# A change to a kernel

A Trainium2 kernel in raw Bass. Each change is traced through the code before it is run; then its result is given, and at the end why.

## The inputs

From the reference program:

~~~python
kernel_name = 'mk_conv_seq_d1_conv_nchw256_r4_849ad8'
_drawn_inputs = setup_inputs
def setup_inputs(seed: int=0):
    np.random.seed(seed)
    _w = jnp.asarray
    def _rec_inputs():
        import jax
        import jax.numpy as jnp
        _gk = jax.random.key(seed)
        x = -0.0003957 + 1 * jax.random.normal(jax.random.fold_in(_gk, 1), (16, 64, 56, 56), jnp.float32)
        return x
    x = _rec_inputs()
    def _L0_conv_setup():
        import jax, jax.numpy as jnp
        import numpy as np
        EPS = 1e-05
        CG_GROUPS = 4
        CG_ALPHA = 2.0
        def conv3x3(x, w, stride=1):
            return jax.lax.conv_general_dilated(x, w, window_strides=(stride, stride), padding=((1, 1), (1, 1)), dimension_numbers=('NCHW', 'OIHW', 'NCHW'))
        def qconv_cg(x, w, theta):
            cin = x.shape[1]
            base = cin // CG_GROUPS
            yp = conv3x3(x[:, :base], w[:, :base])
            yr = conv3x3(x[:, base:], w[:, base:])
            d = jax.nn.sigmoid(CG_ALPHA * (yp - theta[None, :, None, None]))
            return yp + d * yr
        def bn(x, gamma, beta, mean, var):
            inv = gamma * jax.lax.rsqrt(var + EPS)
            return x * inv[None, :, None, None] + (beta - mean * inv)[None, :, None, None]
        key = jax.random.key(seed)
        k0, k1, k2 = jax.random.split(key, 3)
        C = 64
        x = jax.random.normal(k0, (16, C, 56, 56), jnp.float32)
        scale = 1.0 / np.sqrt(C * 9)
        w_a = jax.random.normal(k1, (C, C, 3, 3), jnp.float32) * scale
        w_b = jax.random.normal(k2, (C, C, 3, 3), jnp.float32) * scale
        z = jnp.zeros((C,), jnp.float32)
        o = jnp.ones((C,), jnp.float32)
        return dict(x=x, w_a=w_a, theta_a=z, gamma_a=o, beta_a=z, mean_a=z, var_a=o, w_b=w_b, theta_b=z, gamma_b=o, beta_b=z, mean_b=z, var_b=o)
    _L0_conv_all = _L0_conv_setup()
    _L0_conv_in = {k: v for k, v in _L0_conv_all.items() if k in ('w_a', 'theta_a', 'gamma_a', 'beta_a', 'mean_a', 'var_a', 'w_b', 'theta_b', 'gamma_b', 'beta_b', 'mean_b', 'var_b')}
    del _L0_conv_all
    return {'x': x, 'L0_conv_w_a': _L0_conv_in['w_a'], 'L0_conv_theta_a': _L0_conv_in['theta_a'], 'L0_conv_gamma_a': _L0_conv_in['gamma_a'], 'L0_conv_beta_a': _L0_conv_in['beta_a'], 'L0_conv_mean_a': _L0_conv_in['mean_a'], 'L0_conv_var_a': _L0_conv_in['var_a'], 'L0_conv_w_b': _L0_conv_in['w_b'], 'L0_conv_theta_b': _L0_conv_in['theta_b'], 'L0_conv_gamma_b': _L0_conv_in['gamma_b'], 'L0_conv_beta_b': _L0_conv_in['beta_b'], 'L0_conv_mean_b': _L0_conv_in['mean_b'], 'L0_conv_var_b': _L0_conv_in['var_b']}
def setup_inputs(seed=0):
    import zlib
    import numpy as np
    out = dict(_drawn_inputs(seed))
    spreads = {'L0_conv_theta_a': (0.0, 0.428),
     'L0_conv_gamma_a': (1.0, 0.2),
     'L0_conv_beta_a': (0.0, 0.1),
     'L0_conv_mean_a': (0.0, 0.1),
     'L0_conv_var_a': (1.0, 0.2),
     'L0_conv_theta_b': (0.0, 0.352),
     'L0_conv_gamma_b': (1.0, 0.2),
     'L0_conv_beta_b': (0.0, 0.1),
     'L0_conv_mean_b': (0.0, 0.1),
     'L0_conv_var_b': (1.0, 0.2)}
    factors = {}
    for name, (base, spread) in spreads.items():
        noise = np.random.default_rng([zlib.crc32(name.encode()), seed]).standard_normal(out[name].shape)
        drawn = base * np.exp(spread * noise) if base else spread * noise
        out[name] = jnp.asarray(drawn.astype(out[name].dtype))
    for name, factor in factors.items():
        out[name] = (out[name] * factor).astype(out[name].dtype)
    return out
~~~

## The kernel

This version passes the check below. Parts that the changes do not touch are left out, as marked.

~~~python
from contextlib import ExitStack
import concourse.bass as bass
from concourse import mybir
ALU = mybir.AluOpType
ACT = mybir.ActivationFunctionType
F32 = mybir.dt.float32
F32R = mybir.dt.float32r
P = 128
EPS = 1e-5
ALPHA = 2.0
GROUPS = 4
TAPS = 3
BANK = 512
GR = 16
ROWS = 2 * GR
BLK, BLK_B = 8, 9
SHORT, SHORT_PAIRS = 7, 2
YR_BANKS, YP_BANKS = 5, 3
TURNS = ((0, 1, 2, 3), (0, 3, 2, 1), (1, 0, 3, 2), (2, 1, 0, 3))
ROUND = len(TURNS)
OFFSET = (2, 0, 6, 12)
EARLY = 3
SMALL, WARM, BRIDGE = 2, 7, 1
WARM_BANK = 4
XH_IMGS, X_IMGS, H_IMGS, MIX, Z_RING, OUT_RING = 4, 5, 4, 4, 4, 4
MARGIN = 8
SOON = 4
def gated_conv_pair_kernel(nc, x, w_a, theta_a, gamma_a, beta_a, mean_a, var_a,
                           w_b, theta_b, gamma_b, beta_b, mean_b, var_b, out):
    B, C, H, W = x.shape
    assert C == GROUPS * GR and GROUPS * ROWS == P and B % 2 == 0
    SLOTS = H // 2
    XS = SLOTS + 1
    PITCH = W + 1
    HALF = BLK // 2
    HRING = H_IMGS * SLOTS
    EDGE = BLK
    assert BLK_B * PITCH - 1 <= BANK and SLOTS == 3 * BLK + HALF == 3 * BLK_B + 1 and B % EDGE == 0
    a_slots = []
    for pair in range(B // 2):
        size = SHORT if pair < SHORT_PAIRS else BLK
        for img in (2 * pair, 2 * pair + 1):
            a_slots += [[(img, t, size)] for t in range(0, SLOTS - size + 1, size)]
# ... lines 44 to 46 left out
    NA = len(a_slots)
    a_of = {(img, t): n for n, parts in enumerate(a_slots) for img, first, k in parts
            for t in range(first, first + k)}
    NB, NE = 3 * B, B // EDGE
# ... lines 51 to 56 left out
    def b_slots(n):
        return n // 3, 1 + n % 3 * BLK_B, BLK_B
    def a_needed(blk):
        kind, n = blk
        if kind == "e":
            return a_of[(n + 1) * EDGE - 1, SLOTS - 1] + 1
        img, s0, k = b_slots(n)
        return max(a_of[img, t] for t in range(s0 - 1, s0 + k)) + 1
# ... lines 65 to 72 left out
    TOTAL = len(order)
    assert TOTAL % ROUND == 0
    AHEAD = sum(kind == "a" for kind, n in order[:2 * ROUND])
    def turn(g, b):
        return TURNS[g].index(b % ROUND)
    def visited(g, visit):
        return visit // ROUND * ROUND + TURNS[g][visit % ROUND]
    def visits(g, b):
        return b // ROUND * ROUND + turn(g, b) + 1
    def bank_groups(b):
        return sorted(range(1, GROUPS), key=lambda g: turn(g, b) * 18 + OFFSET[g])
    def group_before(g, b):
        if g == 0 or g == bank_groups(b)[0]:
            return None
        return bank_groups(b)[bank_groups(b).index(g) - 1]
    def slots_of(blk):
        kind, n = blk
        return BLK_B if kind == "b" else EDGE if kind == "e" else sum(k for img, t, k in a_slots[n])
    def leading(blk):
        return 1 - slots_of(blk) % 2
    second_of = {blk: n for n, blk in enumerate(second)}
    def residual_done(img):
        return second_of["b", 3 * img + 2] + 1
    IN_BANK = (TOTAL - 3, TOTAL - 2)
    BY_TWO = len(second) - 2
# ... lines 98 to 101 left out
        last = XS if t + k + HALF >= SLOTS else t + k + 1
        chunks.append((img, t + 1 if t else 0, last) if len(parts) == 1 else None)
    def chunks_needed(n):
        return sum(c is not None for c in chunks[:n + 1])
    with ExitStack() as ctx:
        def sb(name, shape, dt=F32):
            return ctx.enter_context(nc.sbuf_tensor(name, shape, dt))
        def sem(name):
            return ctx.enter_context(nc.semaphore(name))
# ... lines 111 to 114 left out
        h_lo = sb("h_lo", [P, 1 + HRING * PITCH + 1], F32R)
# ... lines 116 to 118 left out
        EDGE_COLS = 1 + EDGE * PITCH + 1
        NAT, PAD = C * TAPS * TAPS, (TAPS + 1) * TAPS * C * 2
        HALF_NAT = GR * TAPS * TAPS
        AT_B = NAT + PAD
        AT_T = AT_B + 5 * HALF_NAT
        early = sb("early", [P, AT_T + 2 * TAPS * P])
        w_nat_a = early[0:C, 0:NAT]
        w_pad = early[0:C, NAT:AT_B].rearrange("o (r b i q) -> o r b i q", r=TAPS + 1, b=TAPS, q=2)
        zeros_b = early[:, AT_B:AT_T].rearrange("p (z n) -> p z n", n=HALF_NAT)[:, 0:5:2]
        w_nat_b = early[:, AT_B:AT_T].rearrange("p (z n) -> p z n", n=HALF_NAT)[:, 1:5:2]
# ... lines 129 to 131 left out
        x_edge = early[:, 0:EDGE * W]
        w_hi = [sb(f"w_hi{k}", [P, 2 * TAPS, P], F32R) for k in range(2)]
        w_lo = [sb(f"w_lo{k}", [P, 2 * TAPS, P], F32R) for k in range(2)]
        w_edge_hi = sb("w_edge_hi", [P, 2 * TAPS, P], F32R)
        w_edge_lo = sb("w_edge_lo", [P, 2 * TAPS, P], F32R)
# ... lines 137 to 151 left out
        psum_flat = ctx.enter_context(nc.psum_tensor("acc", [P, 8 * BANK], F32))
        psum = psum_flat[:].rearrange("p (b n) -> p b n", n=BANK)
        w_landed = [sem(f"w_landed{c}") for c in "ab"]
        prm_landed = sem("prm_landed")
        ident_ready = sem("ident_ready")
        wpad_ready = sem("wpad_ready")
        wpad_odd_ready = sem("wpad_odd_ready")
        wzeros_ready = sem("wzeros_ready")
        wbt_ready = sem("wbt_ready")
        zeros_ready = sem("zeros_ready")
        warm_done = sem("warm_done")
        wt_ready = sem("wt_ready")
        whi_ready = sem("whi_ready")
        wlo_ready = sem("wlo_ready")
        prmdup_ready = sem("prmdup_ready")
        prmT_ready = sem("prmT_ready")
        rvar_ready = sem("rvar_ready")
        rstd0_ready = sem("rstd0_ready")
        prm_chain = sem("prm_chain")
        consts_ready = sem("consts_ready")
        xpads_zero = sem("xpads_zero")
        xcols_zero = sem("xcols_zero")
        probe_zero = sem("probe_zero")
        zlast_ready = sem("zlast_ready")
        hpads_zero = sem("hpads_zero")
        x_first = [sem(f"x_first{n}") for n in range(2)]
        x_second = sem("x_second")
        x_landed = [sem(f"x_landed{n}") for n in range(X_IMGS)]
        xhi0_ready = sem("xhi0_ready")
# ... lines 181 to 198 left out
        def slots(tile, t, k):
            return tile[:, 1 + t * PITCH:1 + (t + k) * PITCH].rearrange("p (s w) -> p s w", w=PITCH)
        def rows_of(bank, blk):
            first, k = bank * BANK, slots_of(blk)
            if leading(blk):
                at = psum_flat[:, first:first + k * PITCH]
            elif bank:
                at = psum_flat[:, first - 1:first - 1 + k * PITCH]
            else:
                return psum_flat[:, 0:k * PITCH].rearrange("p (s w) -> p s w", w=PITCH)[:, :, :W]
            return at.rearrange("p (s w) -> p s w", w=PITCH)[:, :, 1:]
        def filter_rows(zeros_first, r, dx):
            three = zeros_first.rearrange("o (z i a b) -> o i z a b", z=3, a=TAPS, b=TAPS)
            if r == 0:
                return three[:, :, 0:2, 0, dx]
            if r == TAPS:
                return three[:, :, 1:3, TAPS - 1, dx]
            return three[:, :, 1, r - 1:r + 1, dx]
        def yr_rows(b):
            return rows_of(b % YR_BANKS, order[b])
        def yp_rows(b):
            return rows_of(YR_BANKS + b % YP_BANKS, order[b])
        def mixed(b):
            return mix[:, b % MIX, 0:slots_of(order[b]) * W]
        def mix_rows(b):
            return mixed(b).rearrange("p (s w) -> p s w", w=W)
        def z_of(n):
            return z[:, n % Z_RING, 0:slots_of(("a", n)) * W]
        z_last = z[:, NA % Z_RING, 0:EDGE * W]
        def out_of(m):
            return rows_out[:, m % OUT_RING, 0:slots_of(second[m]) * W]
        def in_middle(tile, n):
            parts = a_slots[n]
            img, s, k = parts[0]
            t = (img % H_IMGS) * SLOTS + s
            if len(parts) == 1:
                return slots(tile, t, k)[:, :, 1:1 + W]
            pair = slots(tile, (img % H_IMGS) * SLOTS, 2 * SLOTS).rearrange("p (i s) w -> p i s w", i=2)
            return pair[:, :, s:s + k, 1:1 + W]
        def as_block(tile, n):
            if len(a_slots[n]) == 1:
                return tile.rearrange("p (s w) -> p s w", w=W)
            return tile.rearrange("p (i s w) -> p i s w", i=2, w=W)
        def x_chunk(n):
            img, s0, s1 = chunks[n]
            t = (img % X_IMGS) * XS
            return x32[:, t + s0:t + s1, :]
        def split_chunk(tile, n):
            img, s0, s1 = chunks[n]
            return slots(tile[:, img % XH_IMGS], s0, s1 - s0)[:, :, 1:1 + W]
        def natural_a(rows):
            return w_nat_a.rearrange("o (i a b) -> o a b i", a=TAPS, b=TAPS)[:, rows]
        def edges_kept(eng, n):
            img, t, k = a_slots[n][0]
            img += len(a_slots[n]) - 1
            if n in edge_sources and img >= H_IMGS:
                kept = a_of[img - H_IMGS, t if t == 0 else SLOTS - 1]
                eng.wait_ge(edges_ready, 2 * (edge_sources.index(kept) + 1))
# ... lines 257 to 259 left out
        def rows_at(tile, slot0, dram, img, q, s0, s1):
            if q == 0:
                lo, hi, back = max(s0, 1), s1, 1
            else:
                lo, hi, back = s0, min(s1, SLOTS), 0
            return tile[q:P:2, slot0 + lo:slot0 + hi, :], dram[img, 1 - q, :, lo - back:hi - back, :]
        def load_x(eng, img, s0, s1, done, parities=(0, 1)):
            for q in parities:
                to, src = rows_at(x32, (img % X_IMGS) * XS, x_rows, img, q, s0, s1)
                eng.dma_start(to, src).then_inc(done, 16)
        def store_half(eng, m, q):
            kind, n = second[m]
            if kind == "e":
                to = out[n * EDGE:(n + 1) * EDGE, :, 0 if q else H - 1].rearrange("b c w -> c b w")
            else:
                img, s0, k = b_slots(n)
                to = out_rows[img, 1 - q, :, s0 - 1 + q:s0 - 1 + q + k]
            eng.dma_start(to, rows_out[q:P:2, m % OUT_RING, 0:slots_of(second[m]) * W].rearrange(
                "p (s w) -> p s w", w=W)).then_inc(out_stored[m % OUT_RING], 16)
        @block.sync
        def _(sp):
            def store(m):
                if m == len(second) - 1:
                    sp.wait_ge(last_ready, 1)
                else:
                    sp.wait_ge(out_ready, m + 1)
                for q in range(1 if m >= BY_TWO else 2):
                    store_half(sp, m, q)
            def load_x_edge(n):
                for q, row in ((0, H - 1), (1, 0)):
                    sp.dma_start(x_edge[q:P:2].rearrange("p (b w) -> p b w", w=W),
                                 x[n * EDGE:(n + 1) * EDGE, :, row].rearrange("b c w -> c b w")
                                 ).then_inc(x_edge_landed[n], 16)
            sp.dma_start(w_nat_a, w_a.rearrange("o i a b -> o (i a b)")).then_inc(w_landed[0], 16)
            sp.wait_ge(xpads_zero, 1)
            load_x(sp, 0, 0, SHORT + 1, x_first[0], (0,))
            load_x(sp, 0, SHORT + 1, 2 * SHORT + 1, x_second, (0,))
            load_x(sp, 0, 2 * SHORT + 1, XS, x_landed[0])
            sp.wait_ge(xpads_zero, 2)
            load_x(sp, 1, 0, SHORT + 1, x_first[1])
            load_x(sp, 1, SHORT + 1, XS, x_landed[1])
            for g in range(GROUPS):
                sp.dma_start(w_nat_b[g * ROWS:(g + 1) * ROWS],
                             w_b.rearrange("(h o) (g i) a b -> g o h (i a b)", h=2, g=GROUPS)[g]
                             ).then_inc(w_landed[1], 16)
            load_x(sp, 2, 0, XS, x_landed[2])
            for img in range(3, X_IMGS):
                sp.wait_ge(visit_done[1], 2 * img)
                load_x(sp, img, 0, XS, x_landed[img])
            sp.wait_ge(wt_ready, 2)
            load_x_edge(0)
            for m, (kind, n) in enumerate(second):
                if kind == "b" and n % 3 == 0 and 0 < n and n // 3 - 1 + X_IMGS < B:
                    img = n // 3 - 1
                    sp.wait_ge(zb_ready, residual_done(img))
                    load_x(sp, img + X_IMGS, 0, XS, x_landed[img % X_IMGS])
                if kind == "b" and n == 3 * EDGE + 6:
                    sp.wait_ge(zb_ready, second_of["e", 0] + 1)
                    load_x_edge(1)
                store(m)
            for n in range(OUT_RING):
                sp.wait_ge(out_stored[n], 32 * len(range(n, len(second), OUT_RING)))
        @block.gpsimd
        def _(pool):
            for lo, hi in ((0, P), (P, BANK)):
                nc.gpsimd.memset(h_lo[:, lo:hi].bitcast(F32), 0.0).then_inc(zeros_ready, 1)
            nc.gpsimd.memset(ident[:], 0.0).then_inc(ident_ready, 1)
            pool.wait_ge(ident_ready, 1)
            nc.gpsimd.affine_select(out=ident[:], in_=ident[:], compare_op=ALU.not_equal, fill=1.0,
                                    base=0, pattern=[[-1, C]], channel_multiplier=1
                                    ).then_inc(ident_ready, 1)
            rows = [theta_a, gamma_a, beta_a, mean_a, var_a, theta_b, gamma_b, beta_b, mean_b, var_b]
            for n, v in enumerate(rows):
                pool.dma_start(prm_rows[n:n + 1, :], v.rearrange("(a c) -> a c", a=1)
                               ).then_inc(prm_landed, 16)
            for n, t in enumerate((h_hi, h_lo)):
                if t is h_lo:
                    pool.wait_ge(zeros_ready, 2)
                    pool.wait_ge(warm_done, 1)
                nc.gpsimd.memset(t[:, 0:1].bitcast(F32), 0.0)
                nc.gpsimd.memset(t[:, 1::PITCH].bitcast(F32), 0.0).then_inc(hpads_zero, 2)
            for n, t in enumerate((w_edge_hi, w_edge_lo)):
                nc.gpsimd.memset(t[:].bitcast(F32), 0.0).then_inc(wedge_zero, 1)
                pool.wait_ge(wedge_zero, n + 1)
                pool.wait_ge((whi_ready, wlo_ready)[n], 4)
                for c in range(2):
                    nc.gpsimd.tensor_copy(t[:, c * TAPS:(c + 1) * TAPS, c:P:2],
                                          (w_hi[1], w_lo[1])[n][:, c * TAPS:(c + 1) * TAPS, c:P:2]
                                          ).then_inc(wedge_ready, 1)
            for t in (e_hi, e_lo):
                nc.gpsimd.memset(t[:].bitcast(F32), 0.0).then_inc(ecols_zero, 1)
            pool.wait_ge(ecols_zero, 2)
            for n in edge_sources:
                img, s, k = a_slots[n][0]
                if img == EDGE and s == 0:
                    for g in range(GROUPS):
                        pool.wait_ge(visit_done[g], visits(g, place["e", 0]))
                pair = len(a_slots[n])
                for tile, h, ready in ((e_hi, h_hi, hhi_ready), (e_lo, h_lo, hlo_ready)):
                    pool.wait_ge(ready, (n + 1) * (2 if tile is e_lo else 1))
                    at, to = (SLOTS - 1, tile[:, 0]) if s else (0, tile[:, 1])
                    src = slots(h, (img % H_IMGS) * SLOTS, pair * SLOTS).rearrange("p (i s) w -> p i s w", i=pair)
                    nc.gpsimd.tensor_copy(slots(to, img % EDGE, pair), src[:, :, at]).then_inc(edges_ready, 1)
            m = len(second) - 1
            pool.wait_ge(za_ready, NA + 1)
            pool.wait_ge(x_edge_landed[NE - 1], 32)
            pool.wait_ge(out_stored[m % OUT_RING], 32 * (m // OUT_RING))
            nc.gpsimd.tensor_tensor(out_of(m), z_last, x_edge[:, :], ALU.add).then_inc(zlast_ready, 1)
        @block.tensor
        def _(pe):
            def weights(c, bank):
                pe.wait_ge(wpad_ready, 3 + c)
                pe.wait_ge(wpad_odd_ready, 1 + c)
                for dx in range(TAPS):
                    to = psum[:, bank, dx * P:(dx + 1) * P].rearrange("p (c q) -> p q c", q=2)
                    for mq in range(2):
                        last = pe.transpose(to[:, mq], w_pad[:, 2 * c - mq + 1, dx].rearrange("o i q -> o (i q)"),
                                            ident[:])
                last.then_inc(wt_ready, 1)
            def zeros_product(n):
                return pe.matmul(psum[:, WARM_BANK, 0:n], h_lo[:, 0:P], h_lo[:, 0:n], start=True, stop=True)
            pe.wait_ge(zeros_ready, 1)
            for n in range(SMALL):
                zeros_product(P)
            pe.wait_ge(zeros_ready, 2)
            for n in range(WARM):
                zeros_product(BANK)
            pe.wait_ge(ident_ready, 2)
            for c in range(2):
                weights(c, 6 + c)
            for n in range(BRIDGE):
                mm = zeros_product(P)
            mm.then_inc(warm_done, 1)
            def moving(blk, part, c, dx, g):
                kind, n = blk
                rows = slice(g * ROWS, (g + 1) * ROWS)
                back = 1 - leading(blk)
                if kind == "a":
                    tile = (x_hi, x_lo)[part]
                    parts = a_slots[n]
                    img, s, k = parts[0]
                    at = back + (s + c) * PITCH + dx
                    if len(parts) == 1:
                        return tile[rows, img % XH_IMGS, at:at + k * PITCH - back]
                    return tile[rows, img % XH_IMGS:img % XH_IMGS + 2, at:at + k * PITCH]
                if kind == "e":
                    return (e_hi, e_lo)[part][rows, c, dx:dx + EDGE * PITCH]
                img, s, k = b_slots(n)
                at = back + ((img % H_IMGS) * SLOTS + s - 1 + c) * PITCH + dx
                return (h_hi, h_lo)[part][rows, at:at + k * PITCH - back]
            def sums(bank, blk):
                kind, n = blk
                to = psum[:, bank, 0:slots_of(blk) * PITCH - 1 + leading(blk)]
                if kind == "a" and len(a_slots[n]) == 2:
                    return to.rearrange("p (i w) -> p i w", i=2)
                return to
            UNITS = 2 * TAPS * 3
            SPARE = SHORT * PITCH - 1
            def unit(g, b, u):
                kind, n = blk = order[b]
                hi, lo = {"a": (w_hi[0], w_lo[0]), "b": (w_hi[1], w_lo[1]), "e": (w_edge_hi, w_edge_lo)}[kind]
                kind3, tap = divmod(u, 2 * TAPS)
                part, w = ((0, hi), (0, lo), (1, hi))[kind3]
                c, dx = divmod(tap, TAPS)
                bank = YR_BANKS + b % YP_BANKS if g == 0 else b % YR_BANKS
                alone = g == 0
                return pe.matmul(sums(bank, blk), w[g * ROWS:(g + 1) * ROWS, tap],
                                 moving(blk, part, c, dx, g),
                                 start=(u == 0 and (alone or g == bank_groups(b)[0])),
                                 stop=(u == UNITS - 1 and (alone or g == bank_groups(b)[-1])))
            def begins(g, visit):
                return UNITS * visit + (0 if g == 0 and visit < EARLY else OFFSET[g])
            steps = {}
            for g in (1, 2, 3, 0):
                for visit in range(TOTAL):
                    for u in range(UNITS):
                        steps.setdefault(begins(g, visit) + u, []).append((g, visit, u))
            second_begun = []
            for step in sorted(steps):
                if step == 24:
                    pe.wait_ge(prmdup_ready, 2)
                    pe.transpose(psum[:, 7, 0:10], prm_dup[:].rearrange("n c q -> n (c q)"),
                                 ident[0:10, 0:10]).then_inc(prmT_ready, 1)
                for g in (2, 3):
                    if step < OFFSET[g]:
                        if step == 0:
                            pe.wait_ge(xhi0_ready, 1)
                            pe.wait_ge(whi_ready, 1)
                        pe.matmul(psum[:, g - 1, 0:SPARE], w_hi[0][g * ROWS:(g + 1) * ROWS, 0],
                                  x_hi[g * ROWS:(g + 1) * ROWS, 0, 1:1 + SPARE], start=True, stop=True)
                for g, visit, u in steps[step]:
                    b = visited(g, visit)
                    kind, n = blk = order[b]
                    if u == 0 and g == bank_groups(b)[0]:
                        if kind == "a":
                            if n == 0:
                                pe.wait_ge(xhi0_ready, 1)
                                pe.wait_ge(whi_ready, 1)
                            else:
                                pe.wait_ge(xhi_ready, chunks_needed(n) - 1)
                        else:
                            pe.wait_ge(hhi_ready, a_needed((kind, n)))
                            if (kind, n) == ("b", 0):
                                pe.wait_ge(hpads_zero, 4)
                            if kind == "e":
                                pe.wait_ge(edges_ready, 2 * (edge_sources.index(a_needed(blk) - 1) + 1))
                                pe.wait_ge(wedge_ready, 4)
                        if b >= YR_BANKS:
                            pe.wait_ge(gated_ready, b - YR_BANKS + 1)
                    if b == 0 and g == 1 and u == TAPS:
                        pe.wait_ge(whi_ready, 2)
                    if b == 0 and g == 1 and u in (2 * TAPS, 3 * TAPS):
                        pe.wait_ge(wlo_ready, u // TAPS - 1)
                    if u == 4 * TAPS and g == bank_groups(b)[0]:
                        if kind == "a":
                            pe.wait_ge(xlo_ready, chunks_needed(n))
                        else:
                            pe.wait_ge(hlo_ready, 2 * a_needed((kind, n)))
                    if u == 0 and group_before(g, b):
                        pe.wait_ge(visit_done[group_before(g, b)], visits(group_before(g, b), b))
                    if g == 0 and u == 0 and b >= YP_BANKS:
                        pe.wait_ge(gate_ready, b - YP_BANKS + 1)
                        was, m = order[b - YP_BANKS]
                        if was == "a":
                            pe.wait_ge(za_ready, m + 1)
                        else:
                            pe.wait_ge(zb_ready, second_of[was, m] + 1)
                    if g == 0 and u == 0 and b == 1:
                        pe.wait_ge(wlo_ready, 2)
                    if g == 0 and u == 0 and b == 2:
                        pe.wait_ge(rvar_ready, 1)
                    if u == 0 and b == WARM_BANK and g == bank_groups(b)[0]:
                        pe.wait_ge(warm_done, 1)
                    if kind == "b" and not second_begun:
                        second_begun.append(b)
                        pe.wait_ge(whi_ready, 4)
                        pe.wait_ge(wlo_ready, 4)
                    mm = unit(g, b, u)
                    if u == UNITS - 1:
                        mm.then_inc(visit_done[g], 1)
        @block.scalar
        def _(act):
            def weights_hi(c, bank):
                act.wait_ge(wt_ready, c + 1)
                nc.scalar.activation(w_hi[0][:, c * TAPS:(c + 1) * TAPS].rearrange("p t m -> p (t m)"),
                                     psum[:, bank, 0:TAPS * P], ACT.Copy).then_inc(whi_ready, 1)
            def second_weights_hi(c):
                act.wait_ge(wbt_ready, 4)
                nc.scalar.activation(w_hi[1][:, c * TAPS:(c + 1) * TAPS], w_t[:, c * TAPS:(c + 1) * TAPS], ACT.Copy
                                     ).then_inc(whi_ready, 1)
            def weights_odd():
                act.wait_ge(w_landed[0], 16)
                for row in (0, 2):
                    nc.scalar.activation(w_pad[:, row, :, :, 1], natural_a(row), ACT.Copy).then_inc(wpad_odd_ready, 1)
            def split_hi(n):
                if chunks[n] is None:
                    return
                img, s0, s1 = chunks[n]
                if img == 1 and s0 == 0:
                    act.wait_ge(x_first[1], 32)
                elif img == 0 and s0 == SHORT + 1:
                    act.wait_ge(x_second, 32)
                elif s0 == (2 * SHORT + 1, SHORT + 1, 0)[min(img, 2)]:
                    act.wait_ge(x_landed[img % X_IMGS], 32 * (img // X_IMGS + 1))
                nc.scalar.activation(split_chunk(x_hi, n), x_chunk(n), ACT.Copy).then_inc(xhi_ready, 1)
            act.wait_ge(xpads_zero, 1)
            load_x(nc.scalar, 0, 0, SHORT + 1, x_first[0], (1,))
            load_x(nc.scalar, 0, SHORT + 1, 2 * SHORT + 1, x_second, (1,))
            weights_odd()
            for c in range(2):
                weights_hi(c, 6 + c)
            act.wait_ge(xcols_zero, 1)
            for n in range(1, SOON):
                split_hi(n)
            act.wait_ge(probe_zero, 1)
            nc.scalar.activation(probe[:, 0:1], probe[:, 0:1], ACT.Sqrt)
            act.wait_ge(rvar_ready, 2)
            nc.scalar.activation(rstd0[:], rvar[:], ACT.Sqrt).then_inc(rstd0_ready, 1)
            nc.scalar.activation(probe[:, 1:2], probe[:, 1:2], ACT.Sigmoid)
            for n in range(SOON, AHEAD - 2):
                split_hi(n)
            act.wait_ge(consts_ready, 1)
            def gate(b):
                kind, n = order[b]
                k = 0 if kind == "a" else 1
                act.wait_ge(visit_done[0], visits(0, b))
                if b >= MIX:
                    was, m = order[b - MIX]
                    if was == "a":
                        act.wait_ge(hlo_ready, 2 * (m + 1))
                    else:
                        act.wait_ge(summed_ready, b - MIX + 1)
                nc.scalar.activation(mix_rows(b), yp_rows(b), ACT.Sigmoid, scale=ALPHA,
                                     bias=gate_bias[:, k:k + 1]).then_inc(gate_ready, 1)
                if kind == "a":
                    if n >= Z_RING:
                        act.wait_ge(summed_ready, place["a", n - Z_RING] + 1)
                    nc.scalar.activation(z_of(n).rearrange("p (s w) -> p s w", w=W), yp_rows(b), ACT.Identity,
                                         scale=inv[:, 0:1], bias=shift[:, 0:1]).then_inc(za_ready, 1)
# ... lines 559 to 561 left out
            def finish(b):
                kind, n = order[b]
                act.wait_ge(summed_ready, b + 1)
                if kind == "a":
                    if n == 0:
                        act.wait_ge(hpads_zero, 4)
                    edges_kept(act, n)
                    nc.scalar.activation(in_middle(h_hi, n), as_block(mixed(b), n), ACT.Relu
# ... lines 570 to 573 left out
                if m >= BY_TWO:
                    act.wait_ge(out_ready, m + 1)
                    store_half(nc.scalar, m, 1)
            def split_ahead(first):
                for kind, n in order[first:first + ROUND]:
                    if kind == "a":
                        split_hi(n)
# ... lines 581 to 583 left out
            for first in range(0, TOTAL, ROUND):
                late = first + ROUND == TOTAL
                for b in range(first if first else 2, first + ROUND - late):
                    gate(b)
                if late:
# ... lines 589 to 595 left out
                split_ahead(first + 2 * ROUND)
            act.wait_ge(last_ready, 1)
            store_half(nc.scalar, len(second) - 1, 1)
        @block.vector
        def _(dve):
            def zero_x_pads(lo, hi):
                pads = x32[:, lo * XS:hi * XS].rearrange("p (i s) w -> p i s w", s=XS)
                nc.vector.memset(pads[:, :, 0:XS:XS - 1, :], 0.0).then_inc(xpads_zero, 1)
            zero_x_pads(0, 1)
            zero_x_pads(1, X_IMGS)
            for t in (x_hi, x_lo):
                nc.vector.memset(t[:, :, 0].bitcast(F32), 0.0)
                last = nc.vector.memset(t[:, :, 1::PITCH].bitcast(F32), 0.0)
            last.then_inc(xcols_zero, 1)
            nc.vector.memset(probe[:], 0.0).then_inc(probe_zero, 1)
            for q in range(2):
                nc.vector.memset(w_pad[:, TAPS * q, :, :, q], 0.0).then_inc(wpad_ready, 1)
            nc.vector.memset(zeros_b, 0.0).then_inc(wzeros_ready, 1)
            dve.wait_ge(w_landed[0], 16)
            nc.vector.tensor_copy(w_pad[:, 1], natural_a(slice(0, 2)).rearrange("o a b i -> o b i a")
                                  ).then_inc(wpad_ready, 1)
            nc.vector.tensor_copy(w_pad[:, 2:4, :, :, 0], natural_a(slice(1, 3))).then_inc(wpad_ready, 1)
            def weights_lo(c, bank):
                dve.wait_ge(whi_ready, c + 1)
                part = w_hi[0][:, c * TAPS:(c + 1) * TAPS].rearrange("p t m -> p (t m)")
                nc.vector.tensor_tensor(w_lo[0][:, c * TAPS:(c + 1) * TAPS].rearrange("p t m -> p (t m)"),
                                        psum[:, bank, 0:TAPS * P], part.bitcast(F32),
                                        ALU.subtract).then_inc(wlo_ready, 1)
            def second_weights():
                dve.wait_ge(w_landed[1], 16 * GROUPS)
                dve.wait_ge(wzeros_ready, 1)
                for c in range(2):
                    for mq in range(2):
                        for h in range(2):
                            at = AT_B + 2 * h * HALF_NAT
                            rows = filter_rows(early[:, at:at + 3 * HALF_NAT], 2 * c - mq + 1, slice(0, TAPS))
                            to = w_t[:, c * TAPS:(c + 1) * TAPS].rearrange("p t (o q) -> p t o q", q=2)
                            last = nc.vector.transpose(to[:, :, h * ROWS:(h + 1) * ROWS, mq],
                                                       rows.rearrange("p i q b -> p b i q"))
                    last.then_inc(wbt_ready, 2)
            def second_weights_lo(c):
                dve.wait_ge(whi_ready, 3 + c)
                taps = slice(c * TAPS, (c + 1) * TAPS)
                nc.vector.tensor_tensor(w_lo[1][:, taps], w_t[:, taps], w_hi[1][:, taps].bitcast(F32),
                                        ALU.subtract).then_inc(wlo_ready, 1)
            chain = [0]
            def link(ins):
                chain[0] += 1
                ins.then_inc(prm_chain, 1)
                dve.wait_ge(prm_chain, chain[0])
            def batch_norms():
                dve.wait_ge(prmT_ready, 1)
                nc.vector.tensor_copy(prm[:].rearrange("p k n -> p (k n)"), psum[:, 7, 0:10]
                                      ).then_inc(rvar_ready, 1)
                dve.wait_ge(rvar_ready, 1)
                theta, gamma, beta, mean, var = (prm[:, :, n] for n in range(5))
                link(nc.vector.tensor_scalar(veps[:], var, EPS, None, ALU.add))
                nc.vector.reciprocal(rvar[:], veps[:]).then_inc(rvar_ready, 1)
                dve.wait_ge(rstd0_ready, 1)
                link(nc.vector.tensor_tensor(sq[:], rstd0[:], rstd0[:], ALU.mult))
                link(nc.vector.tensor_tensor(corr[:], sq[:], veps[:], ALU.mult))
# ... lines 657 to 659 left out
                link(nc.vector.tensor_tensor(mi[:], mean, inv[:], ALU.mult))
                link(nc.vector.tensor_tensor(shift[:], beta, mi[:], ALU.subtract))
                nc.vector.tensor_scalar(gate_bias[:], theta, -ALPHA, None, ALU.mult
                                        ).then_inc(consts_ready, 1)
            def split_lo(n):
                if chunks[n] is None:
                    return
                if n:
                    dve.wait_ge(xhi_ready, chunks_needed(n) - 1)
                else:
                    dve.wait_ge(xhi0_ready, 1)
                nc.vector.tensor_tensor(split_chunk(x_lo, n), x_chunk(n), split_chunk(x_hi, n).bitcast(F32),
                                        ALU.subtract).then_inc(xlo_ready, 1)
            dve.wait_ge(x_first[0], 32)
            nc.vector.tensor_copy(split_chunk(x_hi, 0), x_chunk(0)).then_inc(xhi0_ready, 1)
            for c in range(2):
                weights_lo(c, 6 + c)
            for n in range(SOON):
                split_lo(n)
            dve.wait_ge(prm_landed, 160)
            for q in range(2):
                nc.vector.tensor_copy(prm_dup[:, :, q], prm_rows[:]).then_inc(prmdup_ready, 1)
            batch_norms()
            for n in range(SOON, AHEAD - 2):
                split_lo(n)
            for c in range(2):
                split_lo(AHEAD - 2 + c)
            second_weights()
            def gated(b):
                dve.wait_ge(gate_ready, b + 1)
                last = bank_groups(b)[-1]
                dve.wait_ge(visit_done[last], visits(last, b))
                nc.vector.tensor_tensor(mix_rows(b), mix_rows(b), yr_rows(b), ALU.mult).then_inc(gated_ready, 1)
            def row_free(m):
                if m >= OUT_RING:
                    dve.wait_ge(out_stored[m % OUT_RING], 32 * (m // OUT_RING))
            def out_rows_of(m):
                return out_of(m).rearrange("p (s w) -> p s w", w=W)
            def with_input(b):
                kind, n = order[b]
                if kind == "a" or b == TOTAL - 1:
                    return
                m = second_of[kind, n]
                dve.wait_ge(gate_ready, b + 1)
                if b not in IN_BANK:
                    row_free(m)
                if kind == "e":
                    dve.wait_ge(x_edge_landed[n], 32)
                    was = x_edge.rearrange("p (s w) -> p s w", w=W)
                else:
                    img, s, k = b_slots(n)
                    t = (img % X_IMGS) * XS + s
                    was = x32[:, t:t + k, :]
                to = yp_rows(b) if b in IN_BANK else out_rows_of(m)
                nc.vector.scalar_tensor_tensor(to, yp_rows(b), inv[:, 1:2], was, ALU.mult, ALU.add
                                               ).then_inc(zb_ready, 1)
            def summed(b):
                kind, n = order[b]
                dve.wait_ge(gated_ready, b + 1)
                if kind == "a":
                    dve.wait_ge(za_ready, n + 1)
                    nc.vector.scalar_tensor_tensor(mixed(b), mixed(b), inv[:, 0:1], z_of(n), ALU.mult, ALU.add
                                                   ).then_inc(summed_ready, 1)
                else:
                    m = second_of[kind, n]
                    if b == TOTAL - 1:
                        dve.wait_ge(zlast_ready, 1)
                    else:
                        dve.wait_ge(zb_ready, m + 1)
                    if b in IN_BANK:
                        row_free(m)
# ... lines 731 to 735 left out
            def low_parts(b):
                kind, n = order[b]
                if kind != "a":
                    return
                dve.wait_ge(hhi_ready, n + 1)
                edges_kept(dve, n)
                images = len(a_slots[n])
# ... lines 743 to 748 left out
            def split_ahead(first):
                for kind, n in order[first:first + ROUND]:
                    if kind == "a":
                        split_lo(n)
# ... lines 753 to 767 left out
            m = len(second) - 1
            dve.wait_ge(summed_ready, TOTAL)
            nc.vector.tensor_scalar(out_of(m), out_of(m), 0.0, None, ALU.max).then_inc(last_ready, 1)
_PARAMS = [f"L0_conv_{n}_{c}" for c in "ab" for n in ("w", "theta", "gamma", "beta", "mean", "var")]
_INS = ["x"] + _PARAMS
def kernel(**inputs):
# ... lines 774 to 779 left out
    for name in _INS:
        a = _np.ascontiguousarray(inputs[name])
        arrays[f"in_{name}_dram"] = a
        args.append(nc.dram_tensor(f"in_{name}_dram", a.shape, _mybir.dt.from_np(a.dtype), kind="ExternalInput").ap())
    shape = inputs["x"].shape
    args.append(nc.dram_tensor("out_0_dram", shape, _mybir.dt.from_np(_np.dtype("float32")), kind="ExternalOutput").ap())
# ... lines 786 to 789 left out
~~~

## The check

Each version is built for the chip and then run in the instruction-level simulator with its race detector on. The run must end, and the outputs must be finite and agree with the reference within bounds. A version can fail by a data race, a semaphore race, a deadlock, NaN or inf, wrong values, a read of memory that it has not written, or a refusal by the build. The simulator fills memory that was never written with NaN and refuses most reads of bytes that still belong to an earlier tile.

## Change 1, to the kernel above

~~~diff
--- before.py
+++ after.py
@@ -21,7 +21,7 @@
 OFFSET = (2, 0, 6, 12)
 EARLY = 3
 SMALL, WARM, BRIDGE = 2, 7, 1
-WARM_BANK = 4
+WARM_BANK, TAP_BANK = 3, 4
 XH_IMGS, X_IMGS, H_IMGS, MIX, Z_RING, OUT_RING = 4, 5, 4, 4, 4, 4
 MARGIN = 8
 SOON = 4
@@ -161,6 +161,7 @@
         zeros_ready = sem("zeros_ready")
         warm_done = sem("warm_done")
         wt_ready = sem("wt_ready")
+        wtap_ready = sem("wtap_ready")
         whi_ready = sem("whi_ready")
         wlo_ready = sem("wlo_ready")
         prmdup_ready = sem("prmdup_ready")
@@ -293,7 +294,7 @@
             sp.dma_start(w_nat_a, w_a.rearrange("o i a b -> o (i a b)")).then_inc(w_landed[0], 16)
             sp.wait_ge(xpads_zero, 1)
             load_x(sp, 0, 0, SHORT + 1, x_first[0], (0,))
-            load_x(sp, 0, SHORT + 1, 2 * SHORT + 1, x_second, (0,))
+            load_x(sp, 0, SHORT + 1, 2 * SHORT + 1, x_second)
             load_x(sp, 0, 2 * SHORT + 1, XS, x_landed[0])
             sp.wait_ge(xpads_zero, 2)
             load_x(sp, 1, 0, SHORT + 1, x_first[1])
@@ -306,7 +307,7 @@
             for img in range(3, X_IMGS):
                 sp.wait_ge(visit_done[1], 2 * img)
                 load_x(sp, img, 0, XS, x_landed[img])
-            sp.wait_ge(wt_ready, 2)
+            sp.wait_ge(wt_ready, 2 * TAPS)
             load_x_edge(0)
             for m, (kind, n) in enumerate(second):
                 if kind == "b" and n % 3 == 0 and 0 < n and n // 3 - 1 + X_IMGS < B:
@@ -368,14 +369,15 @@
         @block.tensor
         def _(pe):
             def weights(c, bank):
-                pe.wait_ge(wpad_ready, 3 + c)
                 pe.wait_ge(wpad_odd_ready, 1 + c)
                 for dx in range(TAPS):
-                    to = psum[:, bank, dx * P:(dx + 1) * P].rearrange("p (c q) -> p q c", q=2)
+                    pe.wait_ge(wpad_ready, 3 + dx if c == 0 else 6)
+                    to = psum[:, bank if c or dx else TAP_BANK, dx * P:(dx + 1) * P].rearrange("p (c q) -> p q c", q=2)
                     for mq in range(2):
                         last = pe.transpose(to[:, mq], w_pad[:, 2 * c - mq + 1, dx].rearrange("o i q -> o (i q)"),
                                             ident[:])
-                last.then_inc(wt_ready, 1)
+                    last.then_inc(wt_ready, 1)
+                    pe.matmul(psum[:, WARM_BANK, 0:C * 2], h_lo[C:P, 0:P], h_lo[C:P, 0:C * 2], start=True, stop=True)
             def zeros_product(n):
                 return pe.matmul(psum[:, WARM_BANK, 0:n], h_lo[:, 0:P], h_lo[:, 0:n], start=True, stop=True)
             pe.wait_ge(zeros_ready, 1)
@@ -444,7 +446,7 @@
                     if step < OFFSET[g]:
                         if step == 0:
                             pe.wait_ge(xhi0_ready, 1)
-                            pe.wait_ge(whi_ready, 1)
+                            pe.wait_ge(wtap_ready, 1)
                         pe.matmul(psum[:, g - 1, 0:SPARE], w_hi[0][g * ROWS:(g + 1) * ROWS, 0],
                                   x_hi[g * ROWS:(g + 1) * ROWS, 0, 1:1 + SPARE], start=True, stop=True)
                 for g, visit, u in steps[step]:
@@ -454,7 +456,7 @@
                         if kind == "a":
                             if n == 0:
                                 pe.wait_ge(xhi0_ready, 1)
-                                pe.wait_ge(whi_ready, 1)
+                                pe.wait_ge(wtap_ready, 1)
                             else:
                                 pe.wait_ge(xhi_ready, chunks_needed(n) - 1)
                         else:
@@ -466,6 +468,8 @@
                                 pe.wait_ge(wedge_ready, 4)
                         if b >= YR_BANKS:
                             pe.wait_ge(gated_ready, b - YR_BANKS + 1)
+                    if b == 0 and g == 1 and u == 1:
+                        pe.wait_ge(whi_ready, 1)
                     if b == 0 and g == 1 and u == TAPS:
                         pe.wait_ge(whi_ready, 2)
                     if b == 0 and g == 1 and u in (2 * TAPS, 3 * TAPS):
@@ -484,6 +488,8 @@
                             pe.wait_ge(za_ready, m + 1)
                         else:
                             pe.wait_ge(zb_ready, second_of[was, m] + 1)
+                    if u == 0 and b == TAP_BANK and g == bank_groups(b)[0]:
+                        pe.wait_ge(wlo_ready, 1)
                     if g == 0 and u == 0 and b == 1:
                         pe.wait_ge(wlo_ready, 2)
                     if g == 0 and u == 0 and b == 2:
@@ -499,10 +505,11 @@
                         mm.then_inc(visit_done[g], 1)
         @block.scalar
         def _(act):
-            def weights_hi(c, bank):
-                act.wait_ge(wt_ready, c + 1)
-                nc.scalar.activation(w_hi[0][:, c * TAPS:(c + 1) * TAPS].rearrange("p t m -> p (t m)"),
-                                     psum[:, bank, 0:TAPS * P], ACT.Copy).then_inc(whi_ready, 1)
+            def weights_hi(c, bank, lo, hi):
+                act.wait_ge(wt_ready, c * TAPS + hi)
+                return nc.scalar.activation(
+                    w_hi[0][:, c * TAPS + lo:c * TAPS + hi].rearrange("p t m -> p (t m)"),
+                    psum[:, bank, lo * P:hi * P], ACT.Copy)
             def second_weights_hi(c):
                 act.wait_ge(wbt_ready, 4)
                 nc.scalar.activation(w_hi[1][:, c * TAPS:(c + 1) * TAPS], w_t[:, c * TAPS:(c + 1) * TAPS], ACT.Copy
@@ -524,10 +531,10 @@
                 nc.scalar.activation(split_chunk(x_hi, n), x_chunk(n), ACT.Copy).then_inc(xhi_ready, 1)
             act.wait_ge(xpads_zero, 1)
             load_x(nc.scalar, 0, 0, SHORT + 1, x_first[0], (1,))
-            load_x(nc.scalar, 0, SHORT + 1, 2 * SHORT + 1, x_second, (1,))
             weights_odd()
-            for c in range(2):
-                weights_hi(c, 6 + c)
+            weights_hi(0, TAP_BANK, 0, 1).then_inc(wtap_ready, 1)
+            weights_hi(0, 6, 1, TAPS).then_inc(whi_ready, 1)
+            weights_hi(1, 7, 0, TAPS).then_inc(whi_ready, 1)
             act.wait_ge(xcols_zero, 1)
             for n in range(1, SOON):
                 split_hi(n)
@@ -612,15 +619,16 @@
                 nc.vector.memset(w_pad[:, TAPS * q, :, :, q], 0.0).then_inc(wpad_ready, 1)
             nc.vector.memset(zeros_b, 0.0).then_inc(wzeros_ready, 1)
             dve.wait_ge(w_landed[0], 16)
-            nc.vector.tensor_copy(w_pad[:, 1], natural_a(slice(0, 2)).rearrange("o a b i -> o b i a")
-                                  ).then_inc(wpad_ready, 1)
+            for dx in range(TAPS):
+                nc.vector.tensor_copy(w_pad[:, 1, dx], natural_a(slice(0, 2))[:, :, dx].rearrange("o a i -> o i a")
+                                      ).then_inc(wpad_ready, 1)
             nc.vector.tensor_copy(w_pad[:, 2:4, :, :, 0], natural_a(slice(1, 3))).then_inc(wpad_ready, 1)
-            def weights_lo(c, bank):
-                dve.wait_ge(whi_ready, c + 1)
-                part = w_hi[0][:, c * TAPS:(c + 1) * TAPS].rearrange("p t m -> p (t m)")
-                nc.vector.tensor_tensor(w_lo[0][:, c * TAPS:(c + 1) * TAPS].rearrange("p t m -> p (t m)"),
-                                        psum[:, bank, 0:TAPS * P], part.bitcast(F32),
-                                        ALU.subtract).then_inc(wlo_ready, 1)
+            def weights_lo(c, bank, lo, hi):
+                taps = slice(c * TAPS + lo, c * TAPS + hi)
+                return nc.vector.tensor_tensor(w_lo[0][:, taps].rearrange("p t m -> p (t m)"),
+                                               psum[:, bank, lo * P:hi * P],
+                                               w_hi[0][:, taps].rearrange("p t m -> p (t m)").bitcast(F32),
+                                               ALU.subtract)
             def second_weights():
                 dve.wait_ge(w_landed[1], 16 * GROUPS)
                 dve.wait_ge(wzeros_ready, 1)
@@ -672,8 +680,12 @@
                                         ALU.subtract).then_inc(xlo_ready, 1)
             dve.wait_ge(x_first[0], 32)
             nc.vector.tensor_copy(split_chunk(x_hi, 0), x_chunk(0)).then_inc(xhi0_ready, 1)
-            for c in range(2):
-                weights_lo(c, 6 + c)
+            dve.wait_ge(wtap_ready, 1)
+            weights_lo(0, TAP_BANK, 0, 1)
+            dve.wait_ge(whi_ready, 1)
+            weights_lo(0, 6, 1, TAPS).then_inc(wlo_ready, 1)
+            dve.wait_ge(whi_ready, 2)
+            weights_lo(1, 7, 0, TAPS).then_inc(wlo_ready, 1)
             for n in range(SOON):
                 split_lo(n)
             dve.wait_ge(prm_landed, 160)
~~~

### Trace

1. The hunks in order.
- `WARM_BANK` moves from 4 to 3; new `TAP_BANK` = 4.
- New semaphore `wtap_ready`.
- Sync loads both parities of the `x_second` chunk.
- Sync waits `wt_ready` ≥ 6 before `load_x_edge(0)`.
- `weights`: `wpad_ready` wait per `dx`; tap (c=0, dx=0) goes to bank 4; `wt_ready` counts per tap; a new matmul into bank 3 from `h_lo[C:P]` follows each tap.
- Two PE waits change from `whi_ready` 1 to `wtap_ready` 1.
- New PE wait `whi_ready` 1 at b=0, g=1, u=1.
- New PE wait `wlo_ready` 1 at b=4.
- `weights_hi` takes a tap range.
- ScalarE drops its `x_second` load and makes three copies.
- VectorE splits the `w_pad[:, 1]` copy by `dx`; `weights_lo` takes a range.
- VectorE makes three subtractions, the first with no increment.

2. `x_second`: Sync now issues two DMAs of 16 after `sp.wait_ge(xpads_zero, 1)`; `act.wait_ge(x_second, 32)` needs both in full. Closed.

3. `wpad_ready`, all from VectorE: memsets give 1, 2; `dx` copies give 3, 4, 5; the `w_pad[:, 2:4, :, :, 0]` copy gives 6. For c=0 the row `2*c - mq + 1` is 1 or 0. Row 1 at `dx` is covered by wait 3+dx, row 0 q=0 by the first memset, row 0 q=1 by `wpad_odd_ready` 1. For c=1 rows 3 and 2 are covered by wait 6 and `wpad_odd_ready` 2. Shapes: `w_pad[:, 1, dx]` is [64, i=64, q=2]; the source is [64, a=2, i] rearranged to [64, i, a]. They match.

4. `wt_ready` now runs 1..6. ScalarE waits `c*TAPS + hi` = 1, 3, 6 and reads bank 4 columns 0:128, bank 6 columns 128:384, bank 7 columns 0:384, exactly what the transposes write. During the bank 4 read the PE writes only banks 3 and 6; during the bank 6 read, 3 and 7. Sync's wait of 6 covers every read of `w_pad` before `x_edge` overlays `early`; `w_nat_a` reads precede through `wpad_ready` 6 and `wpad_odd_ready` 2. `whi_ready` and `wlo_ready` still reach 2 from the first weights, so the waits for 3 and 4 keep their meaning.

5. Readers of `w_hi[0]`. Tap 0 at step 0 (g=1, g=0 and the spare matmuls) follows `wtap_ready` 1. Tap 1 at step 1: `steps` lists g=1 before g=0, and at b=0 `begins` is 0 for both, so the g=1 wait on `whi_ready` 1 stands ahead of both matmuls. Tap 3 keeps `whi_ready` 2. `w_lo[0]` tap 0 is read at u=6 behind `wlo_ready` 1, raised by the second subtraction; the Trainium skill, PSUM page, states that VectorE's queue is strict FIFO, and the first subtraction stands ahead of it. Bank 4 reuse: b=4 has `bank_groups` = [1, 2, 3], g=1 begins at step 72, and the new `wlo_ready` 1 wait precedes it. The ScalarE read of bank 4 precedes the VectorE read through `wtap_ready`. These are ordered.

6. The new filler matmul: operands `h_lo[64:128, 0:128]` are zeroed under `zeros_ready` 1, waited at the top of the PE program. Both operands start at partition 64, K=64, output [128, 128] fp32 in one bank: legal in shape. GpSimd's later memset of `h_lo` pads waits `warm_done`, raised by the last `zeros_product`; the Trainium skill's TensorE page states that matmuls start and end in program order, so the fillers have finished reading by then.

7. Its neighbours in bank 3. Before: `zeros_product(BANK)` writes `psum[:, 3, 0:512]` from rows 0..127, the full array. The filler writes `psum[:, 3, 0:128]` from rows 64..127, a different row tile. After: `zeros_product(P)`, full array again. Is filler (c=0, dx=0) ordered after the last warm matmul? The waits between are `ident_ready`, `wpad_odd_ready`, `wpad_ready`, none raised by the PE. Nothing on the PE waits for the warm matmuls before that filler.

8. Does queue order suffice? The Trainium skill, PSUM page, says different row tiles cannot access one bank at once, software must synchronise them, and two such writes in one tiling mode raise a collision. The passing code follows this by semaphore: `group_before` waits on `visit_done`, and `pe.wait_ge(warm_done, 1)` stands before the row-tiled write into `WARM_BANK`. A full-array matmul shares rows 64..127 with the filler, and the measured collision concerns tiles of one mode; whether a full-array write and a half-array write can overlap the Trainium skill does not say. The passing code's `warm_done` wait treats a full-to-tile pair as needing a semaphore. Filler after warm matmul, and bridge directly after the last filler, have none. This suspicion stays open.

9. The warm bank and the `warm_done` wait. It now fires at b=3, u=0, g = `bank_groups(3)[0]`. Keys: g=1 turn 1 → 18; g=2 turn 2 → 42; g=3 turn 3 → 66. So g=1 writes bank 3 at visit 1, step 18, behind the wait. Spare matmuls write `psum[:, g - 1]`, banks 1 and 2, never 3. But `warm_done` is raised by the bridge matmul, and the fillers precede it in order. That reuse closes.

10. Bank 4 after the move: the transposes of tap 0 use `w_pad` on partitions 0..63 and write bank 4, which no warm matmul now touches. Banks 6 and 7 likewise get only transposes from rows 0..63 before their readers. The step-24 transpose into bank 7 waits `prmdup_ready` 2, raised after `weights_lo(1, 7, ...)` on VectorE, and that follows `whi_ready` 2.

11. Deadlock: ScalarE waits on `wt_ready`, which needs VectorE's memsets and copies, `weights_odd` and GpSimd's `zeros_ready` and `ident_ready`, all earlier in their queues. VectorE waits on `wtap_ready` after `xhi0_ready` is raised. The PE's waits at steps 0 and 1 need only those. No cycle. Each changed semaphore has one incrementing engine. The left-out parts of `gate`, `finish`, `summed`, `low_parts` and `batch_norms` are not touched by the diff.

12. Weighing step 8 again. The collision needs disjoint rows running together. Every unsynchronised pair with a filler in bank 3 shares rows: full with 64..127, or 64..127 with itself. The disjoint pairs, transposes on rows 0..63 against fillers on rows 64..127, write banks 4, 6, 7 against bank 3. The `warm_done` wait also guards against the fillers, since g=1 uses rows 32..63, disjoint from them. So the stated rule is not broken by a printed line, and in-order completion orders the overlapping writes.

13. No fault is certain. The riskiest new accesses are the filler's write into bank 3, a possible bank conflict with the full-array matmuls, bounded by shared rows, program order and `pe.wait_ge(warm_done, 1)`; and the un-incremented VectorE read of bank 4, closed by `pe.wait_ge(wlo_ready, 1)` at b=4. The version is expected to pass, with a data race as the remaining risk.

Verdict before the run: it passes the check (chance of passing: 66 in 100).

### Result

The version passed the check.

## Why change 1 passed

A near version failed with a data race:

~~~text
PsumBankConflict: PSUM bank conflict (core 0): Activation READ(acc) and the earlier PE WRITE(acc) both use PSUM bank 6, partitions 0-31, and nothing orders them: the earlier instruction is PE instruction #17 and engine Activation is only synchronized with PE instructions through #11.
Prior Instruction I-442 :  PE Matmult out=[dt.float32@acc_set+3329:[[4096, 128], [2, 64]]] in=[dt.float32@ident_set:[[64, 64], [1, 64]], dt.float32@early_set+832:[[3600, 64], [1, 128]]] start_tensor_calc=True stop_tensor_calc=True is_transpose=True tile_size=(64, 128) tile_position=(0, 0)  update:S[wt_ready]++1
[cut]
~~~

From that version to this one (the hunks that bear on the fault; 2 others are left out):

~~~diff
--- before.py
+++ after.py
@@ -22,5 +22,5 @@
 EARLY = 3
 SMALL, WARM, BRIDGE = 2, 7, 1
-WARM_BANK = 4
+WARM_BANK, TAP_BANK = 3, 4
 XH_IMGS, X_IMGS, H_IMGS, MIX, Z_RING, OUT_RING = 4, 5, 4, 4, 4, 4
 MARGIN = 8
@@ -373,5 +373,5 @@
                 for dx in range(TAPS):
                     pe.wait_ge(wpad_ready, 3 + dx if c == 0 else 6)
-                    to = psum[:, bank, dx * P:(dx + 1) * P].rearrange("p (c q) -> p q c", q=2)
+                    to = psum[:, bank if c or dx else TAP_BANK, dx * P:(dx + 1) * P].rearrange("p (c q) -> p q c", q=2)
                     for mq in range(2):
                         last = pe.transpose(to[:, mq], w_pad[:, 2 * c - mq + 1, dx].rearrange("o i q -> o (i q)"),
@@ -489,4 +489,6 @@
                         else:
                             pe.wait_ge(zb_ready, second_of[was, m] + 1)
+                    if u == 0 and b == TAP_BANK and g == bank_groups(b)[0]:
+                        pe.wait_ge(wlo_ready, 1)
                     if g == 0 and u == 0 and b == 1:
                         pe.wait_ge(wlo_ready, 2)
@@ -531,5 +533,5 @@
             load_x(nc.scalar, 0, 0, SHORT + 1, x_first[0], (1,))
             weights_odd()
-            weights_hi(0, 6, 0, 1).then_inc(wtap_ready, 1)
+            weights_hi(0, TAP_BANK, 0, 1).then_inc(wtap_ready, 1)
             weights_hi(0, 6, 1, TAPS).then_inc(whi_ready, 1)
             weights_hi(1, 7, 0, TAPS).then_inc(whi_ready, 1)
~~~

The exposed place is ScalarE's early copy of tap 0. `weights_hi(0, TAP_BANK, 0, 1)` waits only for `wt_ready` ≥ 1, while the PE goes on transposing taps 1 and 2 into bank 6. `bank if c or dx else TAP_BANK` keeps tap 0 in bank 4, so that read shares no bank with the PE's next writes (banks 6, 7 and 3).

The near version had `weights_hi(0, 6, 0, 1)`. Its message names an Activation read and a PE write in bank 6. The write, I-442, has offset 3329 = 6·512 + 257: columns from 257, the `dx` = 2, `mq` = 1 transpose, which raises `wt_ready` to 3. The read's own line is cut, but the message fixes it: after nine warm matmuls (`SMALL` + `WARM`), PE instruction #11 is the second `dx` = 0 transpose, which raises `wt_ready` to 1, and with a filler after each tap #17 is I-442. The only ScalarE read of PSUM behind that count alone is the tap 0 copy of columns 0:128. The bytes are disjoint, yet it is a conflict. The message and the Trainium skill's PSUM page give the same rule: two engines in one bank and quadrant must be ordered, whatever the columns. The original kernel was safe because it raised `wt_ready` once per bank, after all six transposes.

Bank 4 is reused by block 4. `pe.wait_ge(wlo_ready, 1)` holds that write behind VectorE's read of bank 4; the PE has already waited for the same count at b=0, u=6.

The trace in hindsight. Step 4 decided it: it ran `wt_ready` to 1, 3, 6 and found no PE write into bank 4 during the bank 4 read; the near version made that read in bank 6, which the PE was still writing. Step 5 closed the reuse of bank 4. Step 4's lists of banks are too short: nothing holds the c=1 transposes behind the bank 4 read, so the PE may also write bank 7 then, and once `wtap_ready` is raised the step 0 matmuls may write banks 0, 1, 2 and 5 during the bank 6 read. None of these is the bank being read, so its conclusion stands. The doubt of step 8, the filler against full-array matmuls in bank 3, is settled for the checker, which raised nothing; on a chip it was not run, and step 12 closed it by inference from shared rows. Step 5 takes `order[0]` as an "a" block, though the construction of `order` is left out.

To carry over. When a change makes a semaphore count finer so that a PSUM reader starts earlier, list the banks the PE still writes after that count; the early part needs its own bank or quadrant, or those writes a wait for the reader, since disjoint columns of one bank and quadrant still conflict. Then check that the bank's next writer waits for the last reader.
